# A change to a kernel

A Trainium2 kernel in raw Bass. Each change is traced through the code before it is run; then its result is given, and at the end why.

## The inputs

From the reference program:

~~~python
kernel_name = 'mk_xattn_ffn_d2_seqx_r8_9e40f2'
~~~

The reference program's inputs, by name, type and shape:

~~~text
x: float32 [8, 128, 512]
ctx_4096: float32 [8, 128, 512]
mask_BxSxS2_bk0: bool [8, 128, 128]
L0_xattn_position_bias: float32 [32, 128, 128]
L0_xattn_ln_weight: float32 [512]
L0_xattn_w_q: float32 [4096, 512]
L0_xattn_w_k: float32 [4096, 512]
L0_xattn_w_v: float32 [4096, 512]
L0_xattn_w_out: float32 [512, 4096]
L0_ffn_W_base: float32 [512, 512]
L0_ffn_b_base: float32 [512]
L0_ffn_lora_A: float32 [16, 8, 512]
L0_ffn_lora_B: float32 [16, 512, 8]
L0_ffn_router_W: float32 [16, 512]
L0_ffn_router_b: float32 [16]
L0_ffn_domain_prior: float32 [16]
L0_ffn_active: int32 [4]
L1_xattn_Wq: float32 [512, 512]
L1_xattn_bq: float32 [512]
L1_xattn_Wk: float32 [512, 512]
L1_xattn_bk: float32 [512]
L1_ffn_qweight: int32 [512, 384]
L1_ffn_weight_scale: float32 [512, 1]
L1_ffn_weight_zero_point: float32 [512, 1]
L1_ffn_bias: float32 [512]
~~~

## The kernel

This version passes the check below. Parts that the changes do not touch are left out, as marked.

~~~python
from contextlib import ExitStack
import concourse.bass as bass
from concourse import mybir
F32 = mybir.dt.float32
F32R = mybir.dt.float32r
I32 = mybir.dt.int32
U8 = mybir.dt.uint8
ALU = mybir.AluOpType
ACT = mybir.ActivationFunctionType
AX_X = mybir.AxisListType.X
P = 128
BATCH, D, HEADS = 8, 512, 32
NC = D // P
TOK = BATCH * P
HALF = TOK // 2
GROUPS = HEADS // 2
STEPS = 4 * GROUPS
# ... lines 18 to 26 left out
def wait_from(eng, sem, value):
    if not isinstance(value, int) or value > 0:
        eng.wait_ge(sem, value)
def build(nc, x, ctx_nat, ctx_t, mask, bias, ln_w, w_q, w_k, w_v, w_o, w_base, b_base, lora_a, lora_b,
          router_w, router_b, prior, active, wq1, bq1, wk1, bk1, qweight, w_scale, w_zero, ffn_bias, out):
    with ExitStack() as stack:
        top = [(nc.sbuf_base + 63) // 64 * 64]
        sizes = {F32: 4, F32R: 4, I32: 4, U8: 1}
        def place(name, shape, dt, at=None):
            size = sizes[dt]
            for n in shape[1:]:
                size *= n
            if at is None:
                at = top[0]
                top[0] += (size + 31) // 32 * 32
                assert top[0] <= nc.sbuf_usable_end, (name, top)
            return nc.alloc_sbuf_tensor_at(name, shape, dt, offset=at), at
        xt_hi, at_xt_hi = place("xt_hi", [P, NC, TOK], F32R)
        xt_lo, at_xt_lo = place("xt_lo", [P, NC, TOK], F32R)
        ct_hi, at_ct_hi = place("ct_hi", [P, NC, TOK], F32R)
        ct_lo, at_ct_lo = place("ct_lo", [P, NC, TOK], F32R)
        acc, _ = place("acc", [P, BATCH, D], F32)
        wq_hi, at_wq = place("wq_hi", [P, 2, NC, P], F32R)
        wq_lo, _ = place("wq_lo", [P, 2, NC, P], F32R)
        wk_hi, _ = place("wk_hi", [P, 2, NC, P], F32R)
        wk_lo, _ = place("wk_lo", [P, 2, NC, P], F32R)
        wv_hi, wv_lo, wo_hi, wo_lo, at_wv, at_wo = [0, 0], [0, 0], [0, 0], [0, 0], [0, 0], [0, 0]
# ... lines 54 to 59 left out
        raw_k, _ = place("raw_k", [P, 2, NC, P], F32)
        raw_v, _ = place("raw_v", [P, NC, 2 * P], F32)
        raw_o, _ = place("raw_o", [P, 2, D], F32)
        qt, kt, vv, at_qkv = [0, 0], [0, 0], [0, 0], [0, 0]
# ... lines 64 to 72 left out
        probs_t, _ = place("probs_t", [P, 4, P], F32)
        att_hi, at_att_hi = place("att_hi", [P, 4, P], F32R)
        att_lo, _ = place("att_lo", [P, 4, P], F32R)
        bias_sb, _ = place("bias_sb", [P, 2, 2, P], F32)
        mask_sb, _ = place("mask_sb", [P, BATCH, P], F32)
        ident, _ = place("ident", [P, P], F32)
        ones, _ = place("ones", [P, P], F32)
        low_rank_in, _ = place("low_rank_in", [P, NC, ZL], F32)
        low_rank_out, _ = place("low_rank_out", [ACTIVE * RANK + 1, D], F32)
        normed, _ = place("normed", [P, 3, D], F32)
        row_max, _ = place("row_max", [P, 2, 4], F32)
        neg_max, _ = place("neg_max", [P, 2, 4], F32)
        row_sum, _ = place("row_sum", [P, 2, 4], F32)
        row_inv, _ = place("row_inv", [P, 2, 4], F32)
        row_fac, _ = place("row_fac", [P, 2, 4], F32)
        stats, _ = place("stats", [P, BATCH, 6], F32)
        mean_var, _ = place("mean_var", [P, BATCH, 2], F32)
        var_eps, _ = place("var_eps", [P, BATCH], F32)
        rstd, _ = place("rstd", [P, BATCH], F32)
        ms_a, _ = place("ms_a", [P, BATCH], F32)
        ms_b, _ = place("ms_b", [P, BATCH], F32)
        ms_eps, _ = place("ms_eps", [P, BATCH], F32)
        rms, _ = place("rms", [P, BATCH], F32)
        minus_half, _ = place("minus_half", [P, BATCH], F32)
        t_stats, _ = place("t_stats", [P, 3, BATCH, 6], F32)
# ... lines 98 to 104 stand in the diff
        act_i, _ = place("act_i", [1, ACTIVE], I32)
        act_f, _ = place("act_f", [1, 3, ACTIVE], F32)
        targets, _ = place("targets", [1, ZL], F32)
        iota_r, _ = place("iota_r", [1, RANK], I32)
        iota_p, _ = place("iota_p", [P, 1], I32)
        iota_rf, _ = place("iota_rf", [1, RANK], F32)
        iota_pf, _ = place("iota_pf", [P, 1], F32)
        select, _ = place("select", [P, ZL], F32)
        rb_sb, _ = place("rb_sb", [EXPERTS, 2], F32)
        logit_bias, _ = place("logit_bias", [P, 3, ACTIVE], F32)
        logits, _ = place("logits", [P, BATCH, ACTIVE], F32)
        l_max, _ = place("l_max", [P, BATCH, 2], F32)
        l_exp, _ = place("l_exp", [P, BATCH, ACTIVE], F32)
        l_sum, _ = place("l_sum", [P, BATCH, 2], F32)
        alpha, _ = place("alpha", [P, BATCH, ACTIVE], F32)
# ... lines 120 to 126 stand in the diff
        ln_w_rows, _ = place("ln_w_rows", [P, D], F32, at=at_att_hi)
        rms_in = [place(f"rms_in{n}", [P, D], F32, at=at_probs[n])[0] for n in range(2)]
        wk1_raw, _ = place("wk1_raw", [P, NC, D], F32, at=at_raw)
        wq1_raw, _ = place("wq1_raw", [P, NC, D], F32, at=at_raw + 8192)
        wk1_hi, _ = place("wk1_hi", [P, NC, D], F32R, at=at_wv[0])
        wk1_lo, _ = place("wk1_lo", [P, NC, D], F32R, at=at_wo[0])
        wq1_hi, _ = place("wq1_hi", [P, NC, D], F32R, at=at_wq)
        wq1_lo, _ = place("wq1_lo", [P, NC, D], F32R, at=at_wq + 8192)
        mm_hi, _ = place("mm_hi", [P, NC, D], F32R, at=at_raw)
        mm_lo, _ = place("mm_lo", [P, NC, D], F32R, at=at_raw + 8192)
        gg, _ = place("gg", [P, NC, TOK], F32, at=at_xt_hi)
# ... lines 138 to 156 stand in the diff
        a_hi, _ = place("a_hi", [P, NC, P], F32R, at=at_qkv[1])
        a_lo, _ = place("a_lo", [P, NC, P], F32R, at=at_qkv[1] + 2048)
        a_full, _ = place("a_full", [P, NC, P], F32, at=at_qkv[1] + 4096)
        b_full, _ = place("b_full", [P, NC, P], F32, at=at_qkv[1] + 6144)
        c_hi, _ = place("c_hi", [P, NC, P], F32R, at=at_qkv[1] + 8192)
        c_lo, _ = place("c_lo", [P, NC, P], F32R, at=at_qkv[1] + 10240)
        b_probs, _ = place("b_probs", [P, P], F32, at=at_scores[0])
        b_probs_t, _ = place("b_probs_t", [P, P], F32, at=at_scores[0] + 512)
        z_mix_t, _ = place("z_mix_t", [ACTIVE * RANK + 1, P], F32, at=at_scores[0] + 1024)
        junk, _ = place("junk", [P, D], F32, at=at_scores[1])
        def bank(name):
            return stack.enter_context(nc.psum_tensor(name, [P, D], F32))
        ps_s, ps_t, ps_pv, ps_q, ps_k, ps_v = (bank(f"ps_{n}") for n in "s t pv q k v".split())
        ps_o = [bank("ps_o0"), bank("ps_o1")]
# ... lines 171 to 177 stand in the diff
            return S[name]
        ct_in = [sem(f"ct_in{n}") for n in range(NC + 1)]
        x_in = [sem(f"x_in{n}") for n in range(2)]
        wq_in, wk_in, wv_in, wo_in = sem("wq_in"), sem("wk_in"), sem("wv_in"), sem("wo_in")
        bias_in = [sem("bias_in0"), sem("bias_in1")]
        mask_in, ln_in = sem("mask_in"), sem("ln_in")
        const_done, ident_zero, ident_done, mask_done = sem("const_done"), sem("ident_zero"), sem("ident_done"), sem("mask_done")
        ct_hi_done, ct_lo_done = sem("ct_hi_done"), sem("ct_lo_done")
        x_stats, x_mean = sem("x_stats"), sem("x_mean")
        x_chain, x_ve, x_rstd, x_ms, x_rms = sem("x_chain"), sem("x_ve"), sem("x_rstd"), sem("x_ms"), sem("x_rms")
        x_normed, x_resid, x_h, x_t, x_hi, x_lo = (sem(n) for n in ("x_normed", "x_resid", "x_h", "x_t", "x_hi", "x_lo"))
        wq_hi_s, wq_lo_s, wk_hi_s, wk_lo_s = (sem(n) for n in ("wq_hi_s", "wq_lo_s", "wk_hi_s", "wk_lo_s"))
        wv_hi_s, wv_lo_s, wo_hi_s, wo_lo_s = (sem(n) for n in ("wv_hi_s", "wv_lo_s", "wo_hi_s", "wo_lo_s"))
        q_done, k_done, v_done, q_out, k_out, v_out = (sem(n) for n in ("q_done", "k_done", "v_done", "q_out", "k_out", "v_out"))
        s_done, s_shifted, s_max, s_neg, e_done, s_inv, s_fac, p_done = (
            sem(n) for n in ("s_done", "s_shifted", "s_max", "s_neg", "e_done", "s_inv", "s_fac", "p_done"))
        shift_done, pt_done, pt_out, pv_done, att_hi_s, att_lo_s, o_done, o_added = (
            sem(n) for n in ("shift_done", "pt_done", "pt_out", "pv_done", "att_hi_s", "att_lo_s", "o_done", "o_added"))
        w1_in = [sem("wk1_in"), sem("wq1_in")]
        w1_hi_s, w1_lo_s = sem("w1_hi_s"), sem("w1_lo_s")
        vec_in, vec_mul, vec_sum, vec_acc, vec_mm, vec_out = (
# ... lines 199 to 210 stand in the diff
        n_rs = [sem(f"n_rs{k}") for k in range(3)]
        n_xn = [sem(f"n_xn{k}") for k in range(3)]
        n_t = [sem(f"n_t{k}") for k in range(3)]
        a_full_s, a_hi_s, a_lo_s, z_mm, y_mm, zt_mm, zt_out, a_add = (
            sem(n) for n in ("a_full_s", "a_hi_s", "a_lo_s", "z_mm", "y_mm", "zt_mm", "zt_out", "a_add"))
# ... lines 216 to 223 stand in the diff
            pe.matmul(dst, hi_l, hi_r, start=first, stop=False)
            pe.matmul(dst, hi_l, lo_r, start=False, stop=False)
            return pe.matmul(dst, lo_l, hi_r, start=False, stop=last)
        @block.sync
        def _(sp):
# ... lines 229 to 231 left out
            for c in range(NC):
                sp.dma_start(raw_ct[0][:, c, :], ctx_t[:, c, 0:HALF]).then_inc(ct_in[c], 16)
            sp.dma_start(raw_v[:].rearrange("p c d -> p (c d)"), w_v[0]).then_inc(wv_in, 16)
            sp.dma_start(acc[:, 0:4, :], halves(x)[:, 0:4, :]).then_inc(x_in[0], 16)
            sp.dma_start(raw_ct[1][:], ctx_t[:, :, HALF:TOK]).then_inc(ct_in[NC], 16)
            sp.dma_start(ln_w_rows[:], ln_w.broadcast_to([P, D])).then_inc(ln_in, 16)
            sp.dma_start(acc[:, 4:8, :], halves(x)[:, 4:8, :]).then_inc(x_in[1], 16)
# ... lines 239 to 274 left out
            sp.wait_ge(v_done, STEPS)
            sp.dma_start(lora_a_sb[:], lora_a).then_inc(lora_in, 16)
            sp.dma_start(lora_b_sb[:], lora_b).then_inc(lora_in, 16)
            sp.dma_start(router_sb[:], router_w).then_inc(lora_in, 16)
# ... lines 279 to 288 stand in the diff
            for b in range(BATCH):
                sp.wait_ge(c_add, b + 1)
                sp.dma_start(out[b * P:(b + 1) * P, :], acc[:, b, :]).then_inc(stored, 16)
            sp.wait_ge(stored, 16 * BATCH)
        @block.scalar
        def _(act):
            def split_ct(half, c):
                act.wait_ge(ct_in[NC if half else c], 16)
                act.copy(ct_hi[:, c, half * HALF:(half + 1) * HALF], raw_ct[half][:, c, :]).then_inc(ct_hi_done, 1)
            def split_qk(g, head):
                wait_from(act, wq_in, 16 * (g + 1))
                wait_from(act, q_done, 4 * g - 1 + head)
                act.copy(wq_hi[:, head], raw_q[:, head]).then_inc(wq_hi_s, 1)
                wait_from(act, wk_in, 16 * (g + 1))
                wait_from(act, k_done, 4 * g - 1 + head)
                act.copy(wk_hi[:, head], raw_k[:, head]).then_inc(wk_hi_s, 1)
            def split_v(g, n):
                wait_from(act, wv_in, 16 * (g + 1))
                wait_from(act, v_done, 4 * g - 4)
                act.copy(wv_hi[n][:], raw_v[:]).then_inc(wv_hi_s, 1)
            def split_o(g, n):
                wait_from(act, wo_in, 16 * (g + 1))
                wait_from(act, o_done, 8 * g - 8)
                act.copy(wo_hi[n][:], raw_o[:]).then_inc(wo_hi_s, 1)
# ... lines 313 to 391 left out
            exponentials(STEPS - 3, 1)
            q_evac(STEPS - 1, 1, 1)
            act.wait_ge(w1_in[1], 16)
            for c in range(NC):
                act.copy(wq1_hi[:, c, :], wq1_raw[:, c, :]).then_inc(w1_hi_s, 1)
            k_evac(STEPS - 1, 1, 1)
            pt_evac(STEPS - 3)
            attention_high(STEPS - 3)
            def mm_high(m):
                act.wait_ge(mm_done, m + 1)
                if m == 0:
                    act.wait_ge(w1_lo_s, 2 * NC)
                    act.wait_ge(vec_mm, 1)
                act.copy(mm_hi[:, m, :], (ps_q, ps_k)[m % 2][:]).then_inc(mm_hi_s, 1)
            exponentials(STEPS - 2, 0)
            mm_high(0)
            pt_evac(STEPS - 2)
            mm_high(1)
            mm_high(2)
            attention_high(STEPS - 2)
            act.wait_ge(lr_mm, 1)
            act.activation(logit_bias[:, 0, :], ps_v[:, 148:152], ACT.Ln, bias=prior_eps[:, 0:1]).then_inc(lbias, 1)
            mm_high(3)
            exponentials(STEPS - 1, 1)
            act.wait_ge(base_in, 16)
            for c in range(NC):
# ... lines 418 to 426 stand in the diff
            def stage_a(b):
                act.wait_ge(n_t[0], b + 1)
                wait_from(act, z_mm, b)
                act.copy(a_full[:], blocks(ps_s)).then_inc(a_full_s, 1)
                wait_from(act, y_mm, b)
                act.copy(a_hi[:], blocks(ps_s)).then_inc(a_hi_s, 1)
            def stage_a_exp(b):
                act.wait_ge(lg_c, 3 * b + 3)
                act.activation(l_exp[:, b, :], logits[:, b, :], ACT.Exp, bias=l_max[:, b, 1:2],
                               accum_out=l_sum[:, b, 0:1]).then_inc(lg_exp, 1)
            def stage_a_zt(b):
                act.wait_ge(zt_mm, b + 1)
                wait_from(act, y_mm, b)
                act.copy(z_mix_t[:], ps_k[0:ACTIVE * RANK + 1, P:2 * P]).then_inc(zt_out, 1)
            def stage_b(b):
                act.wait_ge(n_t[1], b + 1)
                wait_from(act, bs_mm, b)
                act.copy(b_full[:], blocks(ps_t)).then_inc(b_full_s, 1)
            def stage_b_exp(b):
                act.wait_ge(b_c, 2 * b + 2)
                wait_from(act, bt_mm, b)
                act.activation(b_probs[:], ps_v[:, 0:P], ACT.Exp, bias=b_max[:, b, 1:2], scale=SCORE_SCALE,
                               accum_out=b_sum[:, b, 0:1]).then_inc(b_exp, 1)
            def stage_b_pt(b):
                act.wait_ge(bt_mm, b + 1)
                wait_from(act, at_mm, b)
                act.copy(b_probs_t[:], ps_v[:, 2 * P:3 * P]).then_inc(bt_out, 1)
# ... lines 454 to 481 stand in the diff
                    code(2 * w + 1)
        @block.gpsimd
        def _(pool):
            pool.memset(ident[:], 0.0).then_inc(ident_zero, 1)
            pool.memset(ones[:], 1.0).then_inc(const_done, 1)
# ... lines 487 to 492 left out
            pool.affine_select(out=ident[:], in_=ident[:], compare_op=ALU.not_equal, fill=1.0, base=0,
                               pattern=[[-1, P]], channel_multiplier=1).then_inc(ident_done, 1)
            def rest_qk(head, g):
                wait_from(pool, wq_hi_s, 2 * g + head + 1)
                pool.tensor_tensor(wq_lo[:, head], raw_q[:, head], wq_hi[:, head].bitcast(F32),
                                   ALU.subtract).then_inc(wq_lo_s, 1)
                wait_from(pool, wk_hi_s, 2 * g + head + 1)
                pool.tensor_tensor(wk_lo[:, head], raw_k[:, head], wk_hi[:, head].bitcast(F32),
                                   ALU.subtract).then_inc(wk_lo_s, 1)
            def rest_v(g, n):
                wait_from(pool, wv_hi_s, g + 1)
                pool.tensor_tensor(wv_lo[n][:], raw_v[:], wv_hi[n][:].bitcast(F32), ALU.subtract).then_inc(wv_lo_s, 1)
            def rest_o(g, n):
                wait_from(pool, wo_hi_s, g + 1)
                pool.tensor_tensor(wo_lo[n][:], raw_o[:], wo_hi[n][:].bitcast(F32), ALU.subtract).then_inc(wo_lo_s, 1)
# ... lines 508 to 515 left out
            def x_scale(half):
                cols = slice(4 * half, 4 * half + 4)
# ... lines 518 to 568 left out
            for c in range(NC):
                pool.wait_ge(base_hi_s, c + 1)
                pool.tensor_tensor(base_lo[:, c, :], base_raw[:, c, :], base_hi[:, c, :].bitcast(F32),
                                   ALU.subtract).then_inc(base_lo_s, 1)
            def inv_std(stage, b):
                pool.wait_ge(n_ve[stage], b + 1)
# ... lines 575 to 599 stand in the diff
                cols = slice(half * HALF, (half + 1) * HALF)
                dve.wait_ge(ct_hi_done, NC * half + c + 1)
                dve.tensor_tensor(ct_lo[:, c, cols], raw_ct[half][:, c, :], ct_hi[:, c, cols].bitcast(F32),
                                  ALU.subtract).then_inc(ct_lo_done, 1)
            def x_statistics(half):
                dve.wait_ge(x_in[half], 16)
                tiles = range(4 * half, 4 * half + 4)
                for b in tiles:
                    dve.bn_stats(stats[:, b, :], acc[:, b, :]).then_inc(x_stats, 1)
# ... lines 609 to 611 left out
                cols = slice(4 * half, 4 * half + 4)
                dve.wait_ge(x_mean, 4 * half + 4)
                dve.tensor_scalar(var_eps[:, cols], mean_var[:, cols, 1], EPS, None, ALU.add).then_inc(x_ve, 1)
            def x_mean_square(half):
                cols = slice(4 * half, 4 * half + 4)
                dve.wait_ge(x_rstd, half + 1)
                dve.tensor_tensor(ms_a[:, cols], mean_var[:, cols, 1], rstd[:, cols], ALU.mult).then_inc(x_chain, 1)
                dve.wait_ge(x_chain, 2 * half + 1)
                dve.tensor_tensor(ms_b[:, cols], ms_a[:, cols], rstd[:, cols], ALU.mult).then_inc(x_chain, 1)
                dve.wait_ge(x_chain, 2 * half + 2)
                dve.tensor_scalar(ms_eps[:, cols], ms_b[:, cols], EPS, None, ALU.add).then_inc(x_ms, 1)
# ... lines 623 to 632 left out
            def x_rest(b):
                dve.wait_ge(x_hi, b + 1)
                cols = slice(b * P, (b + 1) * P)
# ... lines 636 to 746 left out
            def weighted_rows(k, w_raw, vec):
                dve.tensor_scalar(normed[:, k, :], w_raw[:, 0, :], bqk[:, vec, 0:1], None, ALU.mult).then_inc(vec_acc, 1)
                for c in range(1, NC):
                    dve.wait_ge(vec_acc, NC * (1 - k) + c)
                    dve.scalar_tensor_tensor(normed[:, k, :], w_raw[:, c, :], bqk[:, vec, c:c + 1], normed[:, k, :],
                                             ALU.mult, ALU.add).then_inc(vec_acc, 1)
            dve.wait_ge(w1_in[0], 16)
            weighted_rows(1, wk1_raw, 0)
            dve.wait_ge(o_done, 2 * (STEPS - 4))
            for c in range(NC):
                dve.wait_ge(w1_hi_s, c + 1)
                dve.tensor_tensor(wk1_lo[:, c, :], wk1_raw[:, c, :], wk1_hi[:, c, :].bitcast(F32),
                                  ALU.subtract).then_inc(w1_lo_s, 1)
# ... lines 760 to 762 left out
            dve.wait_ge(k_done, STEPS)
            for c in range(NC):
                dve.wait_ge(w1_hi_s, NC + c + 1)
                dve.tensor_tensor(wq1_lo[:, c, :], wq1_raw[:, c, :], wq1_hi[:, c, :].bitcast(F32),
                                  ALU.subtract).then_inc(w1_lo_s, 1)
            def mm_rest(m):
                dve.wait_ge(mm_hi_s, m + 1)
                dve.tensor_tensor(mm_lo[:, m, :], (ps_q, ps_k)[m % 2][:], mm_hi[:, m, :].bitcast(F32),
                                  ALU.subtract).then_inc(mm_out, 1)
            def g_evac(n):
                dve.wait_ge(g_done, n + 1)
# ... lines 774 to 783 stand in the diff
                wait_from(dve, codes_s, v)
                dve.tensor_scalar(unpack[:], packed[:, word, :], down, 63, ALU.logical_shift_right,
                                  ALU.bitwise_and).then_inc(unp, 1)
            v_evac(STEPS - 1, 1, 1)
# ... lines 788 to 794 stand in the diff
            dve.tensor_scalar(select[:], ps_v[:, 0:ZL], iota_pf[:, 0:1], None, ALU.is_equal).then_inc(sel_s, 1)
            for n in range(2):
                dve.tensor_scalar(rb_cols[:, n, :], ones[0:EXPERTS, :], rb_sb[:, n:n + 1], None,
                                  ALU.mult).then_inc(rbc_s, 1)
            mm_rest(1)
            mm_rest(2)
            attention_rest(STEPS - 2)
            dve.wait_ge(lr_mm, 1)
            dve.wait_ge(lbias, 1)
            dve.tensor_copy(low_rank_in[:], ps_v[:, 0:NC * ZL].rearrange("p (c z) -> p c z", z=ZL)).then_inc(lr_out, 1)
            dve.wait_ge(lr_out, 1)
            dve.tensor_tensor(logit_bias[:, 1, :], logit_bias[:, 0, :], ps_v[:, 144:148], ALU.add).then_inc(lr_out, 1)
# ... lines 807 to 809 left out
            dve.tensor_copy(low_rank_out[0:ACTIVE * RANK, :], ps_v[0:ACTIVE * RANK, :]).then_inc(lb_out, 1)
            def normalise(stage, b, before, count):
                dve.wait_ge(before, count)
                dve.bn_stats(t_stats[:, stage, b, :], acc[:, b, :]).then_inc(n_st[stage], 1)
                dve.wait_ge(n_st[stage], b + 1)
                dve.bn_aggr(t_mv[:, stage, b, :], t_stats[:, stage, b, :]).then_inc(n_mv[stage], 1)
                dve.wait_ge(n_mv[stage], b + 1)
                dve.tensor_scalar(t_ve[:, stage, b:b + 1], t_mv[:, stage, b, 1:2], EPS, None,
                                  ALU.add).then_inc(n_ve[stage], 1)
            def normalise_end(stage, b):
                dve.wait_ge(n_rs[stage], b + 1)
                wait_from(dve, n_t[stage], b)
                if stage == 2:
                    wait_from(dve, c_sum, b)
                dve.tensor_scalar(normed[:, stage, :], acc[:, b, :], t_mv[:, stage, b, 0:1],
                                  t_rstd[:, stage, b:b + 1], ALU.subtract, ALU.mult).then_inc(n_xn[stage], 1)
            def a_rest(b):
                dve.wait_ge(a_hi_s, b + 1)
                dve.tensor_tensor(a_lo[:], blocks(ps_s), a_hi[:].bitcast(F32), ALU.subtract).then_inc(a_lo_s, 1)
# ... lines 829 to 836 left out
            def a_mix(b):
# ... lines 838 to 840 left out
                dve.tensor_scalar(alpha[:, b, :], l_exp[:, b, :], l_sum[:, b, 1:2], LORA_SCALE, ALU.mult,
                                  ALU.mult).then_inc(z_mixed, 1)
                dve.wait_ge(z_mixed, 3 * b + 2)
                wait_from(dve, zt_mm, b - 1)
                dve.tensor_tensor(z_mix[:, b % 2, 0:ACTIVE * RANK].rearrange("p (e r) -> p e r", r=RANK),
                                  ps_k[:, 0:ACTIVE * RANK].rearrange("p (e r) -> p e r", r=RANK),
                                  alpha[:, b, :].unsqueeze(2).broadcast_to([P, ACTIVE, RANK]),
                                  ALU.mult).then_inc(z_mixed, 1)
            def a_finish(b):
                dve.wait_ge(y_mm, b + 1)
                dve.wait_ge(n_xn[0], b + 1)
                dve.tensor_tensor(acc[:, b, :], ps_q[:], acc[:, b, :], ALU.add).then_inc(a_add, 1)
            def b_softmax(b):
                dve.wait_ge(bs_mm, b + 1)
                dve.tensor_reduce(b_max[:, b, 0:1], ps_v[:, 0:P], AX_X, ALU.max).then_inc(b_c, 1)
                dve.wait_ge(b_c, 2 * b + 1)
                dve.tensor_scalar(b_max[:, b, 1:2], b_max[:, b, 0:1], -SCORE_SCALE, None, ALU.mult).then_inc(b_c, 1)
            def b_finish(b):
# ... lines 859 to 862 left out
                dve.scalar_tensor_tensor(acc[:, b, :], ps_o[0][:], b_sum[:, b, 1:2], acc[:, b, :], ALU.mult,
                                         ALU.add).then_inc(b_add, 1)
# ... lines 865 to 882 stand in the diff
            normalise(0, 0, o_added, ready(0))
            g_evac(0)
            normalise_end(0, 0)
            g_evac(1)
# ... lines 887 to 944 stand in the diff
                head, half = c % 2, c // 2 % 2
                cols = slice(half * HALF, (half + 1) * HALF)
                for m in range(NC):
                    if first_use:
                        pe.wait_ge(ct_lo_done, NC * half + m + 1)
                    last = three(pe, ps_k[:], wk_hi[:, head, m, :], wk_lo[:, head, m, :], ct_hi[:, m, cols],
                                 ct_lo[:, m, cols], m == 0, m == NC - 1)
                last.then_inc(k_done, 1)
            def project_q(t, c):
                head, half = c % 2, c // 2 % 2
                cols = slice(half * HALF, (half + 1) * HALF)
                for m in range(NC):
                    last = three(pe, ps_q[:], wq_hi[:, head, m, :], wq_lo[:, head, m, :], xt_hi[:, m, cols],
                                 xt_lo[:, m, cols], m == 0, m == NC - 1)
                last.then_inc(q_done, 1)
            def project_v(t, c):
                n, first = c // 4 % 2, 4 * (c // 2 % 2) + 2 * (c % 2)
                for j in range(2):
                    cols = slice((first + j) * P, (first + j + 1) * P)
                    for m in range(NC):
                        last = three(pe, ps_v[:, j * 2 * P:(j + 1) * 2 * P], ct_hi[:, m, cols], ct_lo[:, m, cols],
# ... lines 966 to 1016 left out
            def step_scores(s, c):
# ... lines 1018 to 1022 left out
                for j in range(2):
                    cols = slice((2 * (c % 2) + j) * P, (2 * (c % 2) + j + 1) * P)
# ... lines 1025 to 1076 left out
            def product_m(m):
                if m == 0:
                    pe.wait_ge(w1_lo_s, NC)
                    pe.wait_ge(q_out, STEPS)
                    pe.wait_ge(k_out, STEPS)
                wait_from(pe, mm_out, m - 1)
                cols = slice(m * P, (m + 1) * P)
                for c in range(NC):
                    if m == 0:
                        pe.wait_ge(w1_lo_s, NC + c + 1)
                    last = three(pe, (ps_q, ps_k)[m % 2][:], wk1_hi[:, c, cols], wk1_lo[:, c, cols], wq1_hi[:, c, :],
                                 wq1_lo[:, c, :], c == 0, c == NC - 1)
                last.then_inc(mm_done, 1)
            def product_g(n):
                m, half = n % NC, n // NC
                if n == 0:
                    pe.wait_ge(mm_out, NC)
                if n == 2:
                    pe.wait_ge(lb_out, 1)
                if n == 3:
                    pe.wait_ge(pt_out, STEPS)
                if n == 4:
                    pe.wait_ge(att_lo_s, STEPS)
                if n == 5:
                    pe.wait_ge(o_added, 2 * STEPS)
                if n > 5:
                    pe.wait_ge(g_out, n - 1)
                cols, rows = slice(m * P, (m + 1) * P), slice(half * HALF, (half + 1) * HALF)
                for c in range(NC):
# ... lines 1106 to 1119 stand in the diff
            pe.wait_ge(v_out, STEPS)
# ... lines 1121 to 1131 stand in the diff
            pe.matmul(ps_v[:, 0:ZL], ones[0:1, :], targets[:], start=True, stop=True).then_inc(tgt_mm, 1)
            product_m(1)
            step_transpose(s, 6)
# ... lines 1135 to 1139 left out
            for c in range(NC):
                cols = slice(c * P, (c + 1) * P)
                pe.matmul(ps_v[:, c * ZL:c * ZL + ACTIVE * RANK], lora_a_sb[:, cols], select[:, 0:ACTIVE * RANK],
                          start=True, stop=True)
                pe.matmul(ps_v[:, c * ZL + ACTIVE * RANK:(c + 1) * ZL], router_sb[:, cols],
                          select[0:EXPERTS, ACTIVE * RANK:ZL], start=True, stop=True)
            for n in range(2):
                last = pe.matmul(ps_v[:, NC * ZL + ACTIVE * n:NC * ZL + ACTIVE * (n + 1)], rb_cols[:, n, :],
# ... lines 1148 to 1150 left out
            s = STEPS - 1
# ... lines 1152 to 1154 left out
            pe.matmul(ps_v[0:ACTIVE * RANK, :], select[:, 0:ACTIVE * RANK], lora_b_sb[:], start=True,
                      stop=True).then_inc(lb_mm, 1)
            product_g(0)
            step_transpose(s, 7)
            product_g(1)
            step_values(s, 7)
# ... lines 1161 to 1166 stand in the diff
                wait_from(pe, freed, b)
                if b == 0 and stage == 0:
                    pe.wait_ge(s_shifted, STEPS)
# ... lines 1170 to 1176 stand in the diff
                last.then_inc(n_t[stage], 1)
            def a_low_rank(b):
                pe.wait_ge(a_full_s, b + 1)
                if b == 0:
                    pe.wait_ge(g_out, 2)
# ... lines 1182 to 1187 left out
            def a_base(b):
                pe.wait_ge(a_lo_s, b + 1)
                if b == 0:
                    pe.wait_ge(base_lo_s, NC)
                    pe.wait_ge(g_out, 1)
                wait_from(pe, a_add, b)
                for c in range(NC):
                    three(pe, ps_q[:], a_hi[:, c, :], a_lo[:, c, :], base_hi[:, c, :], base_lo[:, c, :], c == 0, False)
            def a_mix_t(b):
                pe.wait_ge(z_mixed, 3 * b + 3)
                pe.transpose(ps_k[0:ACTIVE * RANK + 1, P:2 * P], z_mix[:, b % 2, :], ident[:]).then_inc(zt_mm, 1)
            def a_end(b):
                pe.wait_ge(zt_out, b + 1)
                pe.matmul(ps_q[:], z_mix_t[:], low_rank_out[:], start=False, stop=True).then_inc(y_mm, 1)
            def b_scores(b):
# ... lines 1203 to 1213 stand in the diff
            def b_attend(b):
                pe.wait_ge(bt_out, b + 1)
                if b == 0:
                    pe.wait_ge(ctx_in, 16)
                    pe.wait_ge(o_added, 2 * STEPS)
                wait_from(pe, b_add, b)
                pe.matmul(ps_o[0][:], b_probs_t[:], ctx_sb[:, b, :], start=True, stop=True).then_inc(at_mm, 1)
            def c_product(b):
                pe.wait_ge(c_lo_s, b + 1)
# ... lines 1223 to 1229 stand in the diff
                last.then_inc(c_mm, 1)
            for w in range(BATCH + 3):
                a, b, b_end, c = w, w - 1, w - 2, w - 3
                has_a, has_b, has_b_end, has_c = (0 <= t < BATCH for t in (a, b, b_end, c))
                if has_b_end:
                    b_transpose(b_end)
                if has_a:
# ... lines 1237 to 1265 stand in the diff
    from concourse.bass_utils import run_bass_kernel_spmd
    def get(name):
        return np.asarray(inputs[name])
# ... lines 1269 to 1271 left out
    arrays = {
        "x": keep(get("x").reshape(TOK, D)),
        "ctx_nat": keep(get("ctx_4096").reshape(TOK, D)),
        "ctx_t": keep(get("ctx_4096").reshape(TOK, NC, P).transpose(2, 1, 0)),
# ... lines 1276 to 1306 left out
~~~

## The check

Each version is built for the chip and then run in the instruction-level simulator with its race detector on. The run must end, and the outputs must be finite and agree with the reference within bounds. A version can fail by a data race, a semaphore race, a deadlock, NaN or inf, wrong values, a read of memory that it has not written, or a refusal by the build. The simulator fills memory that was never written with NaN and refuses most reads of bytes that still belong to an earlier tile.

## Change 1, to the kernel above

~~~diff
--- before.py
+++ after.py
@@ -98,7 +98,8 @@
         t_mv, _ = place("t_mv", [P, 3, BATCH, 2], F32)
         t_ve, _ = place("t_ve", [P, 3, BATCH], F32)
         t_rstd, _ = place("t_rstd", [P, 3, BATCH], F32)
-        uw, _ = place("uw", [P, 9], F32)
+        uw, _ = place("uw", [P, NC + 1], F32)
+        r_col, _ = place("r_col", [P, 2, BATCH], F32)
         bqk, _ = place("bqk", [P, 2, NC], F32)
         bqk_mul, _ = place("bqk_mul", [P, NC], F32)
         bqk_sum, _ = place("bqk_sum", [P, 1], F32)
@@ -120,7 +121,7 @@
         z_mix, _ = place("z_mix", [P, 2, ACTIVE * RANK + 1], F32)
         b_max, _ = place("b_max", [P, BATCH, 2], F32)
         b_sum, _ = place("b_sum", [P, BATCH, 2], F32)
-        x_sum, _ = place("x_sum", [P, BATCH, 2], F32)
+        x_sum, _ = place("x_sum", [P, BATCH], F32)
         prior_eps, _ = place("prior_eps", [P, 1], F32)
         raw_ct = [place(f"raw_ct{n}", [P, NC, HALF], F32, at=at_wo[n])[0] for n in range(2)]
         mask_raw, _ = place("mask_raw", [P, BATCH, P], U8, at=at_scores[0])
@@ -138,19 +139,19 @@
         base_hi, _ = place("base_hi", [P, NC, D], F32R, at=at_xt_lo)
         base_lo, _ = place("base_lo", [P, NC, D], F32R, at=at_xt_lo + 8192)
         base_raw, _ = place("base_raw", [P, NC, D], F32, at=at_qkv[0])
-        r_row, _ = place("r_row", [P, TOK], F32, at=at_qkv[0] + 8192)
         lora_a_sb, _ = place("lora_a_sb", [P, D], F32, at=at_wv[1])
         lora_b_sb, _ = place("lora_b_sb", [P, D], F32, at=at_wv[1] + 2048)
         router_sb, _ = place("router_sb", [EXPERTS, D], F32, at=at_wv[1] + 4096)
         rb_cols, _ = place("rb_cols", [EXPERTS, 2, P], F32, at=at_wv[1] + 6144)
-        ww_hi, _ = place("ww_hi", [P, NC, P], F32R, at=at_wo[1])
-        ww_lo, _ = place("ww_lo", [P, NC, P], F32R, at=at_wo[1] + 2048)
-        ww_f, _ = place("ww_f", [P, NC, P], F32, at=at_wo[1] + 4096)
+        kb_rows, _ = place("kb_rows", [P, D], F32, at=at_wo[1])
+        r_junk, _ = place("r_junk", [P, D], F32, at=at_wo[1] + 2048)
+        r_diag = [place(f"r_diag{n}", [P, P], F32, at=at_wo[1] + 4096 + 512 * n)[0] for n in range(2)]
         ctx_sb, _ = place("ctx_sb", [P, BATCH, D], F32, at=at_wv[0])
         codes, _ = place("codes", [P, NC, D], F32R, at=at_wq)
         packed, _ = place("packed", [P, 3, D], I32, at=at_wq + 8192)
         unpack, _ = place("unpack", [P, D], I32, at=at_wq + 8192 + 6144)
         zero_rows, _ = place("zero_rows", [P, D], F32, at=at_ct_lo)
+        shift_rows, _ = place("shift_rows", [P, D], F32, at=at_ct_lo + 14336)
         scale_rows, _ = place("scale_rows", [P, D], F32, at=at_ct_lo + 2048)
         bias_rows, _ = place("bias_rows", [P, D], F32, at=at_ct_lo + 4096)
         f_scr = [place(f"f_scr{n}", [P, D], F32, at=at_ct_lo + 6144 + 2048 * n)[0] for n in range(4)]
@@ -171,7 +172,6 @@
         def blocks(t):
             return t[:].rearrange("p (n c) -> p n c", c=P)
         g_banks = (ps_q, ps_k, ps_v, ps_t, ps_pv, ps_o[1], ps_pv, ps_o[1])
-        r_banks = (ps_v, ps_pv)
         S = {}
         def sem(name):
             S[name] = stack.enter_context(nc.semaphore(name))
@@ -199,12 +199,13 @@
             sem(n) for n in ("vec_in", "vec_mul", "vec_sum", "vec_acc", "vec_mm", "vec_out"))
         mm_done, mm_hi_s, mm_out = sem("mm_done"), sem("mm_hi_s"), sem("mm_out")
         g_done, g_out = sem("g_done"), sem("g_out")
-        ww_s, ww_hi_s, ww_lo_s, r_done, r_out = (sem(n) for n in ("ww_s", "ww_hi_s", "ww_lo_s", "r_done", "r_out"))
+        kb_mm, kb_s, r_sum, r_col_s, r_diag_s = (sem(n) for n in ("kb_mm", "kb_s", "r_sum", "r_col_s", "r_diag_s"))
         base_in, base_hi_s, base_lo_s = sem("base_in"), sem("base_hi_s"), sem("base_lo_s")
         act_in, lora_in, act_chain, iota_s, tgt_mm, sel_s, rbc_s = (
             sem(n) for n in ("act_in", "lora_in", "act_chain", "iota_s", "tgt_mm", "sel_s", "rbc_s"))
         lr_mm, lr_out, lb_mm, lb_out, lbias = (sem(n) for n in ("lr_mm", "lr_out", "lb_mm", "lb_out", "lbias"))
-        ctx_in, packed_in, rows_in, unp, codes_s = (sem(n) for n in ("ctx_in", "packed_in", "rows_in", "unp", "codes_s"))
+        ctx_in, packed_in, rows_in, shift_s, unp, codes_s = (
+            sem(n) for n in ("ctx_in", "packed_in", "rows_in", "shift_s", "unp", "codes_s"))
         n_st = [sem(f"n_st{k}") for k in range(3)]
         n_mv = [sem(f"n_mv{k}") for k in range(3)]
         n_ve = [sem(f"n_ve{k}") for k in range(3)]
@@ -216,8 +217,8 @@
         lg_c, lg_exp, z_mixed = sem("lg_c"), sem("lg_exp"), sem("z_mixed")
         b_full_s, bs_mm, b_c, b_exp, bt_mm, bt_out, at_mm, b_inv, b_add = (
             sem(n) for n in ("b_full_s", "bs_mm", "b_c", "b_exp", "bt_mm", "bt_out", "at_mm", "b_inv", "b_add"))
-        c_hi_s, c_lo_s, c_sum, c_neg, c_mm, c_zero, c_scaled, c_bias, c_add = (
-            sem(n) for n in ("c_hi_s", "c_lo_s", "c_sum", "c_neg", "c_mm", "c_zero", "c_scaled", "c_bias", "c_add"))
+        c_hi_s, c_lo_s, c_sum, c_mm, c_bias, c_shift, c_scaled, c_add = (
+            sem(n) for n in ("c_hi_s", "c_lo_s", "c_sum", "c_mm", "c_bias", "c_shift", "c_scaled", "c_add"))
         stored = sem("stored")
         block = stack.enter_context(nc.Block())
         def three(pe, dst, hi_l, lo_l, hi_r, lo_r, first, last):
@@ -279,10 +280,9 @@
             sp.wait_ge(pv_done, STEPS - 2)
             sp.dma_start(base_raw[:], w_base).then_inc(base_in, 16)
             sp.wait_ge(mm_done, NC)
+            sp.dma_start(ctx_sb[:], ctx_nat.rearrange("(b p) d -> p b d", p=P)).then_inc(ctx_in, 16)
             sp.dma_start(packed[:], qweight).then_inc(packed_in, 16)
-            sp.dma_start(ctx_sb[:], ctx_nat.rearrange("(b p) d -> p b d", p=P)).then_inc(ctx_in, 16)
             sp.wait_ge(g_done, 2 * NC)
-            sp.wait_ge(r_done, 2)
             sp.dma_start(zero_rows[:], w_zero.broadcast_to([P, D])).then_inc(rows_in, 16)
             sp.dma_start(scale_rows[:], w_scale.broadcast_to([P, D])).then_inc(rows_in, 16)
             sp.dma_start(bias_rows[:], ffn_bias.broadcast_to([P, D])).then_inc(rows_in, 16)
@@ -418,9 +418,9 @@
                 act.copy(base_hi[:, c, :], base_raw[:, c, :]).then_inc(base_hi_s, 1)
             pt_evac(STEPS - 1)
             attention_high(STEPS - 1)
-            act.wait_ge(ww_s, NC)
+            act.wait_ge(kb_mm, 1)
             act.wait_ge(o_done, 2 * STEPS)
-            act.copy(ww_hi[:], ww_f[:]).then_inc(ww_hi_s, 1)
+            act.copy(kb_rows[:], ps_v[:]).then_inc(kb_s, 1)
             def code(v):
                 act.wait_ge(unp, v + 1)
                 act.copy(codes[:, v, :], unpack[:]).then_inc(codes_s, 1)
@@ -454,28 +454,28 @@
             def stage_c_sum(b):
                 act.wait_ge(n_xn[2], b + 1)
                 wait_from(act, c_sum, b)
-                act.activation(junk[:], normed[:, 2, :], ACT.Copy, accum_out=x_sum[:, b, 0:1]).then_inc(c_sum, 1)
+                act.activation(junk[:], normed[:, 2, :], ACT.Copy, accum_out=x_sum[:, b:b + 1]).then_inc(c_sum, 1)
             def stage_c(b):
                 act.wait_ge(n_t[2], b + 1)
                 wait_from(act, c_mm, b)
                 act.copy(c_hi[:], blocks(ps_pv)).then_inc(c_hi_s, 1)
-            for w in range(BATCH + 5):
-                a, b, b_end, c = w, w - 1, w - 2, w - 3
-                if 0 <= b_end < BATCH:
+            for w in range(BATCH + 2):
+                a, b, b_end = w, w - 1, w - 2
+                if b_end >= 0:
                     stage_b_pt(b_end)
                 if a < BATCH:
                     stage_a(a)
                     stage_a_exp(a)
+                if 0 <= b < BATCH:
+                    stage_b(b)
                 if w < 2:
                     code(2 * w)
-                if 0 <= c < BATCH:
-                    stage_c_sum(c)
-                if 0 <= b < BATCH:
-                    stage_b(b)
-                if 0 <= c < BATCH:
-                    stage_c(c)
+                if b_end >= 0:
+                    stage_c_sum(b_end)
                 if a < BATCH:
                     stage_a_zt(a)
+                if b_end >= 0:
+                    stage_c(b_end)
                 if 0 <= b < BATCH:
                     stage_b_exp(b)
                 if w < 2:
@@ -575,25 +575,22 @@
                 pool.tensor_tensor(t_rstd[:, stage, b:b + 1], t_ve[:, stage, b:b + 1], minus_half[:, 0:1],
                                    ALU.pow).then_inc(n_rs[stage], 1)
             inv_std(0, 0)
-            pool.wait_ge(ww_hi_s, 1)
-            pool.tensor_tensor(ww_lo[:], ww_f[:], ww_hi[:].bitcast(F32), ALU.subtract).then_inc(ww_lo_s, 1)
-            for w in range(BATCH + 5):
-                b, c, c_end = w - 1, w - 3, w - 4
+            for w in range(BATCH + 3):
+                b, b_end, c = w - 1, w - 2, w - 3
                 if 0 <= b < BATCH:
                     inv_std(1, b)
-                if 0 <= c < BATCH:
-                    inv_std(2, c)
-                if 0 <= c_end < BATCH:
-                    if c_end == 0:
+                if 0 <= b_end < BATCH:
+                    if b_end == 0:
                         pool.wait_ge(rows_in, 48)
-                    wait_from(pool, c_add, c_end - 1)
-                    pool.wait_ge(b_add, c_end + 1)
-                    pool.tensor_tensor(f_scr[c_end % 2][:], acc[:, c_end, :], bias_rows[:], ALU.add).then_inc(c_bias, 1)
-                    pool.wait_ge(c_zero, c_end + 1)
-                    pool.tensor_tensor(f_scr[2 + c_end % 2][:], f_scr[2 + c_end % 2][:], scale_rows[:],
-                                       ALU.mult).then_inc(c_scaled, 1)
+                    inv_std(2, b_end)
+                    wait_from(pool, c_add, b_end - 1)
+                    pool.tensor_tensor(f_scr[b_end % 2][:], acc[:, b_end, :], bias_rows[:], ALU.add).then_inc(c_bias, 1)
                 if w + 1 < BATCH:
                     inv_std(0, w + 1)
+                if 0 <= c < BATCH - 1:
+                    pool.wait_ge(c_scaled, c + 1)
+                    pool.wait_ge(c_shift, c + 1)
+                    pool.tensor_tensor(acc[:, c, :], f_scr[2 + c % 2][:], f_scr[c % 2][:], ALU.add).then_inc(c_add, 1)
         @block.vector
         def _(dve):
             def ct_rest(half, c):
@@ -774,10 +771,20 @@
                 m, half = n % NC, n // NC
                 dve.tensor_scalar(gg[:, m, half * HALF:(half + 1) * HALF], g_banks[n][:], uw[:, m:m + 1], None,
                                   ALU.add).then_inc(g_out, 1)
-            def r_evac(half):
-                dve.wait_ge(r_done, half + 1)
-                dve.tensor_scalar(r_row[:, half * HALF:(half + 1) * HALF], r_banks[half][:], uw[:, 2 * NC:2 * NC + 1],
-                                  None, ALU.add).then_inc(r_out, 1)
+            def r_batch(b):
+                if b == 0:
+                    dve.wait_ge(ctx_in, 16)
+                    dve.wait_ge(kb_s, 1)
+                wait_from(dve, r_sum, b)
+                dve.scalar_tensor_tensor(r_junk[:], ctx_sb[:, b, :], 1.0, kb_rows[:], ALU.mult, ALU.mult,
+                                         accum_out=r_col[:, 0, b:b + 1]).then_inc(r_sum, 1)
+            def r_diagonal(b):
+                dve.wait_ge(r_sum, b + 1)
+                dve.tensor_scalar(r_col[:, 1, b:b + 1], r_col[:, 0, b:b + 1], uw[:, NC:NC + 1], None,
+                                  ALU.add).then_inc(r_col_s, 1)
+                dve.wait_ge(r_col_s, b + 1)
+                wait_from(dve, bs_mm, b - 1)
+                dve.tensor_scalar(r_diag[b % 2][:], ident[:], r_col[:, 1, b:b + 1], None, ALU.mult).then_inc(r_diag_s, 1)
             def unpack_code(v):
                 word, down = ((0, 0), (0, 6), (1, 0), (2, 0))[v]
                 dve.wait_ge(packed_in, 16)
@@ -788,7 +795,7 @@
             attention_rest(STEPS - 3)
             step(TURNS - 1, 6, drain=True)
             dve.wait_ge(vec_mm, 1)
-            dve.tensor_copy(uw[:], ps_v[:, 0:9]).then_inc(vec_out, 1)
+            dve.tensor_copy(uw[:], ps_v[:, 0:NC + 1]).then_inc(vec_out, 1)
             mm_rest(0)
             dve.wait_ge(tgt_mm, 1)
             dve.wait_ge(act_chain, 10)
@@ -865,18 +872,16 @@
             def c_rest(b):
                 dve.wait_ge(c_hi_s, b + 1)
                 dve.tensor_tensor(c_lo[:], blocks(ps_pv), c_hi[:].bitcast(F32), ALU.subtract).then_inc(c_lo_s, 1)
+            def c_shift_rows(b):
                 dve.wait_ge(c_sum, b + 1)
-                dve.tensor_scalar(x_sum[:, b, 1:2], x_sum[:, b, 0:1], -1.0, None, ALU.mult).then_inc(c_neg, 1)
-            def c_zero_point(b):
-                dve.wait_ge(c_neg, b + 1)
+                dve.wait_ge(c_bias, b + 1)
+                dve.wait_ge(shift_s, 1)
+                dve.scalar_tensor_tensor(f_scr[b % 2][:], shift_rows[:], x_sum[:, b:b + 1], f_scr[b % 2][:], ALU.mult,
+                                         ALU.add).then_inc(c_shift, 1)
+            def c_scale(b):
                 dve.wait_ge(c_mm, b + 1)
                 wait_from(dve, c_add, b - 1)
-                dve.scalar_tensor_tensor(f_scr[2 + b % 2][:], zero_rows[:], x_sum[:, b, 1:2], ps_o[1][:], ALU.mult,
-                                         ALU.add).then_inc(c_zero, 1)
-            def c_finish(b):
-                dve.wait_ge(c_scaled, b + 1)
-                dve.wait_ge(c_bias, b + 1)
-                dve.tensor_tensor(acc[:, b, :], f_scr[2 + b % 2][:], f_scr[b % 2][:], ALU.add).then_inc(c_add, 1)
+                dve.tensor_tensor(f_scr[2 + b % 2][:], ps_o[1][:], scale_rows[:], ALU.mult).then_inc(c_scaled, 1)
             def ready(b):
                 return 2 * (STEPS - 2) if b < 4 else 2 * STEPS
             dve.wait_ge(vec_mm, 1)
@@ -887,58 +892,64 @@
             attention_rest(STEPS - 1)
             g_evac(2)
             add_output(STEPS - 1, LOOP_STEPS - 1)
+            g_evac(3)
             dve.wait_ge(vec_out, 1)
-            dve.wait_ge(o_done, 2 * STEPS)
-            for c in range(NC):
-                dve.tensor_scalar(ww_f[:, c, :], ones[:], uw[:, NC + c:NC + c + 1], None, ALU.mult).then_inc(ww_s, 1)
-            g_evac(3)
-            for w in range(BATCH + 5):
-                a, b, b_end, c, c_end = w, w - 1, w - 2, w - 3, w - 4
-                has_a, has_b, has_b_end, has_c, has_c_end = (0 <= t < BATCH for t in (a, b, b_end, c, c_end))
+            for w in range(BATCH + 3):
+                a, b, b_end, c = w, w - 1, w - 2, w - 3
+                has_a, has_b, has_b_end, has_c = (0 <= t < BATCH for t in (a, b, b_end, c))
                 if has_b:
                     normalise(1, b, a_add, b + 1)
-                if has_c:
-                    normalise(2, c, b_add, c + 1)
-                if has_c_end:
-                    if c_end == 0:
-                        dve.wait_ge(rows_in, 48)
-                    c_zero_point(c_end)
+                if has_a:
+                    a_rest(a)
                 if w < 2:
                     unpack_code(2 * w)
-                if has_a:
-                    a_rest(a)
                 if has_b_end:
                     b_finish(b_end)
+                    normalise(2, b_end, b_add, b_end + 1)
+                if w == 1:
+                    g_evac(6)
+                if w == 0:
+                    g_evac(4)
                 if has_b:
                     normalise_end(1, b)
+                if has_c:
+                    c_scale(c)
                 if has_a:
                     a_route(a)
-                if has_c:
-                    normalise_end(2, c)
+                if has_b_end:
+                    normalise_end(2, b_end)
                 if has_a:
                     a_mix(a)
-                if w < 3:
-                    g_evac(4 + (0, 1, 3)[w])
+                if has_b_end:
+                    if b_end == 0:
+                        dve.wait_ge(rows_in, 48)
+                        dve.scalar_tensor_tensor(shift_rows[:], zero_rows[:], -1.0, scale_rows[:], ALU.mult,
+                                                 ALU.mult).then_inc(shift_s, 1)
                 if w < 2:
                     unpack_code(2 * w + 1)
-                if has_c_end:
-                    c_finish(c_end)
+                    for n in range(4):
+                        r_batch(4 * w + n)
                 if a + 1 < BATCH:
                     normalise(0, a + 1, o_added, ready(a + 1))
-                if has_c:
-                    c_rest(c)
+                if has_a:
+                    r_diagonal(a)
+                if has_b_end:
+                    c_rest(b_end)
+                if w == 0:
+                    g_evac(5)
+                if w == 1:
+                    g_evac(7)
                 if has_b:
                     b_softmax(b)
                 if a + 1 < BATCH:
                     normalise_end(0, a + 1)
+                if has_b_end:
+                    c_shift_rows(b_end)
                 if has_a:
                     a_finish(a)
-                if w == 0:
-                    r_evac(0)
-                if w == 1:
-                    g_evac(6)
-                if w == 2:
-                    r_evac(1)
+            dve.wait_ge(c_scaled, BATCH)
+            dve.tensor_tensor(acc[:, BATCH - 1, :], f_scr[2 + (BATCH - 1) % 2][:], f_scr[(BATCH - 1) % 2][:],
+                              ALU.add).then_inc(c_add, 1)
         @block.tensor
         def _(pe):
             def project_k(t, c, first_use=False):
@@ -1106,14 +1117,9 @@
                     last = three(pe, g_banks[n][:], mm_hi[:, c, cols], mm_lo[:, c, cols], ct_hi[:, c, rows],
                                  ct_lo[:, c, rows], c == 0, c == NC - 1)
                 last.then_inc(g_done, 1)
-            def product_r(half):
-                pe.wait_ge(ww_lo_s, 1)
-                pe.wait_ge(g_out, (3, 7)[half])
-                rows = slice(half * HALF, (half + 1) * HALF)
-                for c in range(NC):
-                    last = three(pe, r_banks[half][:], ww_hi[:, c, :], ww_lo[:, c, :], ct_hi[:, c, rows], ct_lo[:, c, rows],
-                                 c == 0, c == NC - 1)
-                last.then_inc(r_done, 1)
+            def spread_kb():
+                pe.wait_ge(g_out, 3)
+                pe.matmul(ps_v[:], ones[:], normed[:, 1, :], start=True, stop=True).then_inc(kb_mm, 1)
             s = STEPS - 2
             step_scores(s, 6)
             product_m(0)
@@ -1121,11 +1127,9 @@
             pe.wait_ge(vec_acc, 2 * NC)
             pe.wait_ge(vec_sum, 1)
             pe.wait_ge(const_done, 4)
-            for k in range(2):
-                for m in range(NC):
-                    pe.matmul(ps_v[:, NC * k + m:NC * k + m + 1], normed[:, k, m * P:(m + 1) * P], ones[:, 0:1],
-                              start=True, stop=True)
-            pe.matmul(ps_v[:, 2 * NC:2 * NC + 1], ones[:], bqk_sum[:], start=True, stop=True).then_inc(vec_mm, 1)
+            for m in range(NC):
+                pe.matmul(ps_v[:, m:m + 1], normed[:, 0, m * P:(m + 1) * P], ones[:, 0:1], start=True, stop=True)
+            pe.matmul(ps_v[:, NC:NC + 1], ones[:], bqk_sum[:], start=True, stop=True).then_inc(vec_mm, 1)
             output(s - 1, 5)
             pe.wait_ge(vec_out, 1)
             pe.wait_ge(act_chain, 10)
@@ -1161,6 +1165,7 @@
             product_g(2)
             output(s, 7)
             product_g(3)
+            spread_kb()
             banks = (ps_s, ps_t, ps_pv)
             def transpose(stage, b, freed):
                 pe.wait_ge(n_xn[stage], b + 1)
@@ -1170,7 +1175,7 @@
                 if b == 0 and stage == 1:
                     pe.wait_ge(g_out, 4)
                 if b == 0 and stage == 2:
-                    pe.wait_ge(r_out, 2)
+                    pe.wait_ge(g_out, 2 * NC - 1)
                 for m in range(NC):
                     src = normed[:, stage, m * P:(m + 1) * P] if stage < 2 else normed[:, stage, m:D:NC]
                     last = pe.transpose(banks[stage][:, m * P:(m + 1) * P], src, ident[:])
@@ -1203,11 +1208,13 @@
                 pe.wait_ge(b_full_s, b + 1)
                 wait_from(pe, bt_out, b)
                 pe.wait_ge(g_out, NC if b < 4 else 2 * NC)
-                pe.wait_ge(r_out, 1 if b < 4 else 2)
+                pe.wait_ge(r_diag_s, b + 1)
+                if b == 0:
+                    pe.wait_ge(kb_s, 1)
                 cols = slice(b * P, (b + 1) * P)
                 for c in range(NC):
                     pe.matmul(ps_v[:, 0:P], b_full[:, c, :], gg[:, c, cols], start=(c == 0), stop=False)
-                pe.matmul(ps_v[:, 0:P], ones[0:1, :], r_row[0:1, cols], start=False, stop=True).then_inc(bs_mm, 1)
+                pe.matmul(ps_v[:, 0:P], ones[:], r_diag[b % 2][:], start=False, stop=True).then_inc(bs_mm, 1)
             def b_transpose(b):
                 pe.wait_ge(b_exp, b + 1)
                 pe.transpose(ps_v[:, 2 * P:3 * P], b_probs[:], ident[:]).then_inc(bt_mm, 1)
@@ -1223,7 +1230,7 @@
                 if b == 0:
                     pe.wait_ge(codes_s, 4)
                     pe.wait_ge(g_out, 2 * NC)
-                wait_from(pe, c_zero, b)
+                wait_from(pe, c_scaled, b)
                 for c in range(NC):
                     pe.matmul(ps_o[1][:], c_hi[:, c, :], codes[:, c, :], start=(c == 0), stop=False)
                     last = pe.matmul(ps_o[1][:], c_lo[:, c, :], codes[:, c, :], start=False, stop=(c == NC - 1))
@@ -1237,29 +1244,25 @@
                     transpose(0, a, a_lo_s)
                 if has_b_end:
                     b_attend(b_end)
+                if has_c:
+                    c_product(c)
+                if w < 2:
+                    product_g(4 + 2 * w)
                 if has_a:
                     a_low_rank(a)
-                    a_base(a)
-                if w < 3:
-                    product_g(4 + (0, 1, 3)[w])
                 if has_b:
                     transpose(1, b, b_full_s)
-                if has_c:
-                    transpose(2, c, c_lo_s)
                 if has_a:
+                    a_base(a)
                     a_mix_t(a)
+                if w < 2:
+                    product_g(5 + 2 * w)
+                if has_b_end:
+                    transpose(2, b_end, c_lo_s)
                 if has_b:
                     b_scores(b)
                 if has_a:
                     a_end(a)
-                if has_c:
-                    c_product(c)
-                if w == 0:
-                    product_r(0)
-                if w == 1:
-                    product_g(6)
-                if w == 2:
-                    product_r(1)
 def kernel(**inputs):
     import numpy as np
     import concourse.bacc as bacc
~~~

### Trace

1. Hunks in order.
- Placements: `uw` shrinks to NC+1 columns, `r_col` is added, `x_sum` loses a dimension.
- Overlays: `r_row` and `ww_*` go; `kb_rows`, `r_junk`, `r_diag` go on `at_wo[1]`; `shift_rows` goes at `at_ct_lo + 14336`. `r_banks` goes.
- Semaphores: `kb_mm, kb_s, r_sum, r_col_s, r_diag_s, shift_s, c_shift` are new; `ww_*`, `r_done`, `r_out`, `c_neg`, `c_zero` go.
- SP: `ctx_sb` loads before `packed`; the `r_done` wait goes.
- ACT: copies `ps_v` to `kb_rows`; its loop has 10 trips, reordered.
- Pool: drops `ww_lo`; loop of 11 trips; does the final add for c = 0..6.
- DVE: `r_batch`, `r_diagonal`, `c_shift_rows`, `c_scale`, reordered loop, and a tail add for batch 7.
- PE: `spread_kb`, fewer vector products, diagonal product in `b_scores`, reordered loop.

2. Overlay bytes. `raw_ct[1]`, 8192 bytes, already sits on `at_wo[1]`. `kb_rows` takes 0..2048, `r_junk` 2048..4096, and the diagonals 4096..5120. The final output products must have finished reading there. ACT waits `o_done, 2 * STEPS` before writing `kb_rows`, and DVE waits `kb_s` before `r_junk` and then the diagonals, so those writes are ordered. `ct_lo` is 4*1024*4 = 16384 bytes; `f_scr` ends at 14336 and `shift_rows` at exactly 16384. Its write follows `rows_in >= 48`, whose DMAs follow `g_done >= 8`, so `ct_lo` is free.

3. Is the new bias arithmetic the old one? `spread_kb` multiplies ones by `normed[:, 1, :]`, so every partition of `ps_v` gets the column sums in natural d order. `ctx_nat` rows match: `ctx_sb[p, b, d]` is token b*128+p. `r_batch` sums over d into `r_col[:, 0, b]`, and `uw[:, NC]` adds the scalar. Ones times the diagonal gives r[j] on every row, which equals the former `r_row` term. All four new operands are fp32; the PSUM destination is 512 columns for `ps_v`, one bank. Values hold.

4. Does `normed[:, 1, :]` survive until `spread_kb`? The first overwrite is `normalise_end(1, 0)`, behind `a_add >= 1`, itself behind `y_mm >= 1`. That product comes later on PE, and the Trainium skill's TensorE page says matmuls complete in program order. Slot 0 is overwritten only after DVE's `vec_mm` wait. Closed.

5. Bank `ps_v`: `product_g(2)` is evacuated at `g_out` = 3, which `spread_kb` awaits. ACT reads it after `kb_mm`, and `b_scores(0)` waits `kb_s >= 1` before writing. No overlap.

6. G banks. PE now issues products 4, 5 in trip 0 and 6, 7 in trip 1; DVE evacuates 4, 5, 6, 7 in that order. Product 6 waits `g_out` 5 (`ps_pv` free), product 7 waits 6 (`ps_o[1]` free). Stage 2's transpose uses `ps_pv` and waits `g_out >= 7`, which includes evacuation 6.

7. Deadlock, w = 0. PE transposes, then product 4, then `a_low_rank` after `a_full_s` 1. ACT supplies both A copies, DVE `a_rest`, `unpack_code(0)`, `g_evac(4)`, route; ACT exp, `code(0)`; DVE mix gives `z_mixed` 3; PE mixes and runs product 5; ACT gives `zt_out` 1. DVE's `unpack_code(1)` needs `codes_s` 1, already given. `r_diagonal(0)` needs only `r_sum` 1 and `g_evac(5)` needs product 5. No cycle.

8. w = 1: `g_evac(6)` needs product 6, placed before `a_low_rank(1)`. Product 7 needs `g_out` 6. `b_scores(0)` has `r_diag_s` 1 from trip 0. w = 2: Pool gets `rows_in` 48 and `n_ve[2]` 1; ACT's `stage_c(0)` needs PE's stage-2 transpose after `a_mix_t(2)`, which needs `z_mixed` 9 from DVE's mix. `c_shift_rows(0)` finds `c_sum` 1, `c_bias` 1, `shift_s` 1. Middle trip w = 5: `c_scale(2)` needs `c_add` 1, given by Pool in trip 3. These proceed.

9. Is Pool's read of `acc` for `c_bias` still ordered, with `b_add` removed? `inv_std(2, b)` waits `n_ve[2] >= b+1`, produced by the chain DVE starts after `b_add >= b+1`. Ordered. Pool's write of `acc[:, c]` waits `c_shift >= c+1`, which waited `c_bias`, signalled by Pool's own read, and `c_sum`, itself after `n_xn[2]`, the last reader on DVE. Ordered.

10. Scratch reuse: `f_scr[b % 2]` is rewritten by Pool once `c_add >= b-1`, so batch b-2 is added. `f_scr[2 + b % 2]` has the same wait in `c_scale`. The tail add reads DVE's own `c_shift` result for batch 7 after waiting for `c_scaled` 8, a later DVE instruction. The skill's tensor-engine page calls the DVE queue strict FIFO, so that wait covers it.

11. `c_add` now has two engines incrementing it: Pool for 0..6 (values 1..7), DVE for 7. Is DVE's increment ordered after Pool's seventh? Pool trip w = 9 first does `inv_std(2, 7)` and `c_bias` for 7 after `c_add >= 6`, and only then the add for c = 6, behind `c_scaled >= 7` and `c_shift >= 7`.

12. DVE trip w = 9 runs `c_shift_rows(7)` behind `c_bias >= 8`, which Pool signals before its seventh add. At w = 10 `c_scale(7)` waits `c_mm >= 8` and `wait_from(dve, c_add, b - 1)`, that is `c_add >= 6`. The tail waits only `c_scaled >= 8`. PE's `c_product(7)` waits `c_lo_s` 8 and `c_scaled` 7, and ACT's stage C never waits `c_add`. Nothing leads from the seventh Pool add to DVE's last add.

13. SP's store loop at b = 6 waits `c_add >= 7`. Six Pool increments plus DVE's one satisfy it, as do seven Pool increments. In the first case the DMA reads `acc[:, 6, :]` while Pool has not finished writing it. The usual timing has Pool earlier, yet no wait enforces that. Formerly all eight increments came from DVE, so each value named one batch.

14. Weighing: layout, banks, arithmetic and progress close. The remaining fault is the intermediate wait on `c_add`, which unordered increments from Pool and DVE can meet. Values would probably come out right by timing, but the race detector should report this semaphore first; the dependent unordered DMA read follows from the same cause. The forecast is a semaphore race.

Verdict before the run: it fails with a semaphore race (chance of passing: 17 in 100).

### Result

The version failed with a semaphore race.

~~~text
SemaphoreRace: DVE (I-2861) increments semaphore 250:c_add from 7 to 8 and is not ordered after SP (I-332)'s wait for it >= 7, which can be met by Pool (I-1406) (incremented it to 7) and also by this update: on hardware the wait may pass after either.
~~~

## Trying a fix

Step 12 found it: the tail waits only `c_scaled`, so DVE's I-2861, the 7-to-8 increment of `c_add`, can replace Pool's I-1406 in SP's I-332 wait for 7. Making that tail also await seven Pool increments keeps the split of the adds.

~~~diff
--- before.py
+++ after.py
@@ -949,4 +949,5 @@
                     a_finish(a)
             dve.wait_ge(c_scaled, BATCH)
+            dve.wait_ge(c_add, BATCH - 1)
             dve.tensor_tensor(acc[:, BATCH - 1, :], f_scr[2 + (BATCH - 1) % 2][:], f_scr[(BATCH - 1) % 2][:],
                               ALU.add).then_inc(c_add, 1)
~~~

DVE's increment now follows all seven of Pool's, the ones SP's wait for 7 counts, so the store of batch 6 must follow its add. Pool's seventh add needs `c_scaled` and `c_shift` at 7, both supplied before the tail, so no cycle arises. The residual risk is a hidden report, for instance on the tail's read of the `c_shift` result, which rests on DVE's in-order completion. That weighs little against the closed order. Chance of passing: 87 in 100.

The patched version passed the check.

The run confirms that the one added wait is enough for the check; the patched version was not run on a chip. It cures the fault. It gives up the overlap of DVE's add of batch 7 with Pool's add of batch 6, and the rest of the change stays. Another place to mend is a semaphore of its own for DVE's add, which SP's last store would await beside the seven Pool increments.

## Why change 1 failed

For a wait for at least a count, an increment that the wait did not count is safe when it is ordered after the wait, or after the increments that the wait counted. DVE's add of batch 7 had neither order. This rule is the race detector's. Before the change DVE made all eight increments on one queue, so each value named one batch.

A chip could be harmed. The Trainium skill's overview says engines run in parallel and are ordered only by semaphores, so if DVE overtook Pool, SP could store `acc[:, 6, :]` before Pool wrote it. That order needs Pool to lag, and it is not run.

The trace in hindsight. The forecast was right, and by the true cause. Steps 11 to 13 hold and decided it: they set Pool's seven increments beside DVE's one, saw that `c_scale(7)` waits only for 6, and saw that "Six Pool increments plus DVE's one satisfy" SP's wait for 7. The result bears out step 12, that no path through `c_product(7)` and ACT's stage C orders the pair. It does not show the early store that step 13 describes, which is not run. The patched version passed, so the check found no second fault behind the first.

To carry over. When part of a count moves to a second engine, check for each intermediate wait on that semaphore whether the other engine's increment could fill it, and whether that increment is ordered after the wait itself or after the increments that the wait counts. Either order is enough.
